# A change to a kernel

A Trainium2 kernel in raw Bass. Each change is traced through the code before it is run; then its result is given, and at the end why.

## The inputs

The reference program's inputs, by name, type and shape:

~~~text
x: float32 [8, 512, 512]
ctx_1024: float32 [8, 120, 512]
mask_Bx1xSxS2_ik1: int32 [8, 1, 512, 120]
L0_xattn_wq: float32 [512, 512]
L0_xattn_bq: float32 [512]
L0_xattn_wk: float32 [512, 512]
L0_xattn_bk: float32 [512]
L0_xattn_wv: float32 [512, 512]
L0_xattn_bv: float32 [512]
L0_xattn_wo: float32 [512, 512]
L0_xattn_bo: float32 [512]
L0_ffn_w1: float32 [2048, 512]
L0_ffn_b1: float32 [2048]
L0_ffn_w2: float32 [512, 2048]
L0_ffn_b2: float32 [512]
~~~

## The kernel

This version passes the check below. Parts that the changes do not touch are left out, as marked.

~~~python
from contextlib import ExitStack
import concourse.bass as bass
from concourse import mybir
# ... lines 4 to 9 stand in the diff
P = 128
LN_EPS = 1e-5
RMS_EPS = 1e-5
QUANT_FLOOR = 1e-5
QMAX = 127.0
MASKED_SCORE = 1e-9
MAGIC = 12582912.0
def xattn_bitffn_kernel(nc, x, ctx_in, mask, wq, bq, wk, bk, wv, bv, wo, bo, w1, b1, w2, b2, out):
    NB, S, D = x.shape
    S2 = ctx_in.shape[1]
    F = w1.shape[0]
    HD = 32
    HG = P // HD
    G = D // P
    T = S // P
    KD = D // P
    KF = F // P
    U = G * T
    CH = 512
    FC = F // CH
# ... lines 30 to 32 left out
    with ExitStack() as stack:
        def sb(name, shape, dt=F32):
            return stack.enter_context(nc.sbuf_tensor(name, shape, dt))
# ... lines 36 to 39 left out
        ident = sb("ident", [P, P])
        ident_b = sb("ident_b", [P, P], BF16)
        ones = sb("ones", [P, P])
        neg_half = sb("neg_half", [P, T])
# ... lines 44 to 79 stand in the diff
        bn1 = sb("bn1", [P, T, 6])
        mv1 = sb("mv1", [P, T, 2])
# ... lines 82 to 85 left out
        ln2 = sb("ln2", [P, 5, T])
        y = sb("y", [P, T, D])
# ... lines 88 to 105 stand in the diff
            wo_full x2_ready ln2_part ln2_stats ln2_math
            y_ready y_abs y_scales y_magic qx_ready x2b2_ready
            f_full f_evac gelu_done sq_done h_abs h_rms h_scales h_magic qh_ready""".split()
# ... lines 109 to 115 stand in the diff
                   f_full=8 * T, f_evac=8 * T, gelu_done=T, sq_done=T, h_abs=T, h_rms=2 * T, h_scales=4 * T,
                   h_magic=T, qh_ready=T)
        credit = dict(f_evac=2, qh_ready=2, out0=16, out1=16)
        def wait(eng, name, batch, k):
            v = batch * per[name] + (k + credit.get(name, 0))
            if not isinstance(v, int) or v > 0:
                eng.wait_ge(s[name], v)
# ... lines 123 to 128 left out
        QO = [("q", 0), ("q", 1), ("q", 2), ("o", 0), ("q", 3), ("o", 1), ("o", 2), ("o", 3)]
        FU = []
        for t in range(T + 1):
            if t < T:
                FU += [("xT", t, 0)] + [("z", t, c) for c in range(FC)]
# ... lines 134 to 172 stand in the diff
                    wait(sp, "f_evac", b, FU.index(("y", t, 0)) + 1)
# ... lines 174 to 198 stand in the diff
                return ps_f[n % 2]
            def ffn_xT(b, t):
                wait(pe, "qx_ready", b, t + 1)
                bank = f_bank(b, ("xT", t, 0))[:].bitcast(BF16)
                for k in range(KD):
                    last = nc.tensor.transpose(bank[:, k * P:(k + 1) * P], q_x[:, t, k * P:(k + 1) * P], ident_b[:])
                last.then_inc(s["f_full"], 1)
            def ffn_up(b, t):
                wait(pe, "f_evac", b, FU.index(("xT", t, 0)) + 1)
# ... lines 208 to 214 stand in the diff
                wait(pe, "qh_ready", b, t + 1)
                for j in range(2):
# ... lines 217 to 230 stand in the diff
                if piece == 1:
                    ffn_xT(b, t)
                elif piece == 2:
                    ffn_up(b, t)
                    if t > 0:
# ... lines 236 to 254 stand in the diff
                    last.then_inc(s["pt_full"], 1)
            def before_units(a, first):
                wait(pe, "ctx_loaded", a, 16)
                wait(pe, "x2_ready", a - 1, 3)
                for k in range(KD):
                    last = nc.tensor.transpose(ps_s[0][:, k * S2:(k + 1) * S2], ctx_s[:, k * P:(k + 1) * P],
# ... lines 261 to 267 stand in the diff
                if first:
                    pe.wait_ge(s["wk_in"], 16)
                    pe.wait_ge(s["wv_in"], 16)
                for g in range(G):
                    for k in range(KD):
                        last = nc.tensor.matmul(ps_s[1][:, g * S2:(g + 1) * S2], wk_s[:, k, g * P:(g + 1) * P],
                                                ctxT[:, k], start=(k == 0), stop=(k == KD - 1))
                last.then_inc(s["kv_full"], 1)
                for k in range(KD):
                    last = nc.tensor.matmul(ps_s[0][0:S2, :], ctxT[:, k], wv_s[:, k], start=(k == 0),
                                            stop=(k == KD - 1))
                last.then_inc(s["kv_full"], 1)
            def scores(a, u):
                g, t = divmod(u, T)
                if u == 0:
                    wait(pe, "kv_evac", a, 3)
                elif u >= 2:
                    wait(pe, "exp_done", a, u - 1)
                if t == 0:
                    wait(pe, "qo_evac", a, QO.index(("q", g)) + 1)
                nc.tensor.matmul(ps_s[u % 2][:, 0:GK], qT[:, g, t * P:(t + 1) * P], kblk[:, g],
                                 start=True, stop=True).then_inc(s["sc_full"], 1)
            def transpose_probs(a, u):
# ... lines 291 to 296 stand in the diff
                last.then_inc(s["pt_full"], 1)
# ... lines 298 to 303 stand in the diff
                    last = nc.tensor.matmul(ps_a[n % 2][i * HD:(i + 1) * HD, :], v_s[:, h * HD:(h + 1) * HD],
                                            probT[0:S2, g % 2, i], start=True, stop=True)
# ... lines 306 to 322 stand in the diff
                if attention:
                    before_units(a, first)
                for u in range(U):
                    g, t = divmod(u, T)
                    if attention:
# ... lines 328 to 333 stand in the diff
                        if u >= 2:
# ... lines 335 to 340 stand in the diff
                    if more:
                        transpose_xn(a + 1, (0, 1))
                    attend(a, G - 1)
                    if more:
                        transpose_xn(a + 1, (2, 3))
                    project_out(a, (0, 1), first)
                if ffn:
                    ffn_hT(b, T - 1)
                    ffn_down(b, T - 1)
                if attention:
# ... lines 351 to 370 stand in the diff
                step(b)
            step(NB - 2, more=False)
            step(NB - 1, attention=False)
        @block.scalar
        def _(act):
# ... lines 376 to 382 stand in the diff
                                   ps_t[n % 2][0:S2, :].rearrange("p (h q) -> p h q", h=HG)
                                   ).then_inc(s["pt_evac"], 1)
            def evac_qo(a, what, g):
                n = QO.index((what, g))
                wait(act, "qo_full", a, n + 1)
                if what == "q":
# ... lines 389 to 395 stand in the diff
                    last = nc.scalar.activation(prob[:, u % 3, i * S2:(i + 1) * S2],
                                                ps_s[u % 2][:, i * S2:(i + 1) * S2], ACT.Exp,
                                                bias=nmax[:, u % 4, i:i + 1], accum_out=psums[:, u % 4, i:i + 1])
                last.then_inc(s["exp_done"], 1)
            def gelu(b, t):
# ... lines 401 to 409 stand in the diff
                for u in range(U):
                    g, t = divmod(u, T)
                    if attention:
# ... lines 413 to 418 stand in the diff
                        if u >= 2:
# ... lines 420 to 425 stand in the diff
                    if more:
                        evac_pt(a + 1, 0)
                        evac_pt(a + 1, 1)
                    evac_qo(a, "o", G - 1)
                    if more:
# ... lines 431 to 440 stand in the diff
            step(NB - 1, attention=False)
# ... lines 442 to 475 stand in the diff
                v.bn_stats(out=bn1[:, t], in_=xn[:, t]).then_inc(s["ln1_part"], 1)
                wait_apart(dve, "ln1_part", a, t + 1)
                v.bn_aggr(out=mv1[:, t], in_=bn1[:, t]).then_inc(s["ln1_stats"], 1)
            def ln1_apply(a, t):
                wait(dve, "ln1_rstd", a, 1)
                v.tensor_scalar(xn[:, t], xn[:, t], mv1[:, t, 0:1], rstd1[:, t:t + 1], ALU.subtract, ALU.mult
# ... lines 482 to 488 stand in the diff
                              ).then_inc(s["kv_evac"], 1)
                wait(dve, "kv_full", a, 2)
                for i in range(HG):
                    r = slice(i * HD, (i + 1) * HD)
                    last = v.tensor_tensor(kblk[r, :, i], ps_s[1][r, 0:G * S2].rearrange("p (g c) -> p g c", g=G),
# ... lines 494 to 500 stand in the diff
                if u == 0:
                    wait(dve, "hidden_ready", a, 1)
                wait_apart(dve, "sc_full", a, u + 1)
                v.copy_predicated(sc, hidden_key[:, t].unsqueeze(1).to_broadcast([P, HG, S2]),
                                  masked_c[:].unsqueeze(2).to_broadcast([P, HG, S2])).then_inc(s["sc_masked"], 1)
                wait(dve, "sc_masked", a, u + 1)
                v.tensor_reduce(out=nmax[:, u % 4], in_=sc, op=ALU.max, axis=AX_X, negate=True
                                ).then_inc(s["sc_max"], 1)
# ... lines 509 to 521 stand in the diff
                v.bn_aggr(out=mv2[:, t], in_=bn2[:, t]).then_inc(s["ln2_stats"], 1)
            def quantize_x(b):
                wait(dve, "ln2_math", b, 2)
                wait(dve, "out0", b, 0)
                wait(dve, "out1", b, 0)
# ... lines 527 to 529 left out
                for t in range(T):
                    wait(dve, "y_ready", b, t + 1)
                    v.tensor_reduce(out=yq[:, 0, t:t + 1], in_=y[:, t], op=ALU.max, axis=AX_X,
                                    apply_absolute_value=True).then_inc(s["y_abs"], 1)
                wait(dve, "y_abs", b, T)
                wait(dve, "ln2_math", b, 6)
                v.tensor_tensor(yq[:, 1], yq[:, 0], ln2[:, 4], ALU.mult).then_inc(s["y_scales"], 1)
                wait(dve, "y_scales", b, 1)
                v.tensor_scalar(yq[:, 1], yq[:, 1], QUANT_FLOOR, None, ALU.max).then_inc(s["y_scales"], 1)
                wait(dve, "y_scales", b, 2)
                v.reciprocal(yq[:, 2], yq[:, 1]).then_inc(s["y_scales"], 1)
                v.tensor_scalar(y_deq[:], yq[:, 1], w_deq[:, 0:1], None, ALU.mult).then_inc(s["y_scales"], 1)
                wait(dve, "y_scales", b, 4)
                v.tensor_tensor(yq[:, 3], yq[:, 2], ln2[:, 4], ALU.mult).then_inc(s["y_scales"], 1)
                wait(dve, "y_scales", b, 5)
                v.tensor_scalar(yq[:, 3], yq[:, 3], QMAX, None, ALU.mult).then_inc(s["y_scales"], 1)
# ... lines 546 to 549 left out
            def f_bank(b, use):
                n = FU.index(use)
                wait(dve, "f_full", b, n + 1)
# ... lines 553 to 559 stand in the diff
                for c in range(FC):
                    bank = f_bank(b, ("z", t, c))
# ... lines 562 to 564 left out
            def quantize_h(b, t):
                wait(dve, "gelu_done", b, t + 1)
                v.tensor_reduce(out=hs[:, 3, t:t + 1], in_=hid[:, t % 2], op=ALU.max, axis=AX_X,
                                apply_absolute_value=True).then_inc(s["h_abs"], 1)
# ... lines 569 to 573 left out
                v.reciprocal(hs[:, 5, t:t + 1], hs[:, 4, t:t + 1]).then_inc(s["h_scales"], 1)
# ... lines 575 to 581 left out
                v.tensor_scalar(hid[:, t % 2], hid[:, t % 2], hs[:, 6, t:t + 1], MAGIC, ALU.mult, ALU.add
                                ).then_inc(s["h_magic"], 1)
# ... lines 584 to 590 stand in the diff
                if t == 0:
                    wait(dve, "x2b2_ready", b, 1)
                v.scalar_tensor_tensor(y[:, t], bank[:], h_deq[:, t:t + 1], y[:, t], ALU.mult, ALU.add
                                       ).then_inc(s["f_evac"], 1)
            def ffn_piece(b, u):
                t, piece = divmod(u, 4)
# ... lines 597 to 600 left out
                elif piece == 2:
                    evac_up(b, t)
                    if t > 0:
# ... lines 604 to 610 stand in the diff
                    evac_kv(a)
                if ffn:
                    quantize_x(b)
                for u in range(U):
                    if attention:
                        softmax_max(a, u)
                        if u >= 1:
                            softmax_inv(a, u - 1)
                        if next_ln and 8 <= u < 12:
# ... lines 620 to 640 stand in the diff
            v.memset(pinv[:], 0.0).then_inc(s["out1"], credit["out1"])
            v.memset(kblk[:], 0.0).then_inc(s["kblk_zero"], 1)
            for t in range(T):
# ... lines 644 to 656 stand in the diff
            step(NB - 1, attention=False)
        @block.gpsimd
        def _(pool):
            gp = nc.gpsimd
            def ln1_math(a):
                wait_apart(pool, "ln1_stats", a, T)
                gp.tensor_scalar(veps1[:], mv1[:, :, 1], LN_EPS, 1.0, ALU.add, ALU.mult).then_inc(s["ln1_veps"], 1)
                wait(pool, "ln1_veps", a, 1)
# ... lines 665 to 671 stand in the diff
                gp.tensor_scalar(ln2[:, 0], mv2[:, :, 1], LN_EPS, 1.0, ALU.add, ALU.mult).then_inc(s["ln2_math"], 1)
                wait(pool, "ln2_math", b, 1)
                gp.tensor_tensor(ln2[:, 1], ln2[:, 0], neg_half[:], ALU.pow).then_inc(s["ln2_math"], 1)
                wait(pool, "ln2_math", b, 2)
                gp.tensor_tensor(ln2[:, 2], mv2[:, :, 1], ln2[:, 1], ALU.mult).then_inc(s["ln2_math"], 1)
                wait(pool, "ln2_math", b, 3)
                gp.tensor_tensor(ln2[:, 3], ln2[:, 2], ln2[:, 1], ALU.mult).then_inc(s["ln2_math"], 1)
                wait_apart(pool, "ln2_math", b, 4)
                gp.tensor_scalar(ln2[:, 3], ln2[:, 3], RMS_EPS, 1.0, ALU.add, ALU.mult).then_inc(s["ln2_math"], 1)
                wait(pool, "ln2_math", b, 5)
                gp.tensor_tensor(ln2[:, 4], ln2[:, 3], neg_half[:], ALU.pow).then_inc(s["ln2_math"], 1)
            def round_x(b):
# ... lines 684 to 687 left out
                gp.tensor_tensor(y[:], x2[:], b2_row[:].unsqueeze(1).to_broadcast([P, T, D]), ALU.add
                                 ).then_inc(s["x2b2_ready"], 1)
# ... lines 690 to 694 left out
            def rms_h(b, t):
# ... lines 696 to 699 left out
                gp.tensor_tensor(hs[:, 2, t:t + 1], hs[:, 1, t:t + 1], neg_half[:, 0:1], ALU.pow
# ... lines 701 to 719 stand in the diff
                        rms_h(b, u // 4 - 1)
                    if ffn and u % 4 == 1 and u > 1:
                        round_h(b, u // 4 - 1)
            gp.memset(ident[:], 0.0).then_inc(s["consts_pool"], 1)
# ... lines 724 to 726 left out
            pool.wait_ge(s["consts_pool"], 2)
# ... lines 728 to 738 stand in the diff
            step(NB - 2, next_ln=False)
            step(NB - 1, attention=False)
# ... lines 741 to 743 left out
def kernel(**inputs):
    import numpy as _np
# ... lines 746 to 752 stand in the diff
        arrays[f"in_{name}_dram"] = a
# ... lines 754 to 760 left out
~~~

## The check

Each version is built for the chip and then run in the instruction-level simulator with its race detector on. The run must end, and the outputs must be finite and agree with the reference within bounds. A version can fail by a data race, a semaphore race, a deadlock, NaN or inf, wrong values, a read of memory that it has not written, or a refusal by the build. The simulator fills memory that was never written with NaN and refuses most reads of bytes that still belong to an earlier tile.

## Change 1, to the kernel above

~~~diff
--- before.py
+++ after.py
@@ -4,6 +4,7 @@
 ALU = mybir.AluOpType
 ACT = mybir.ActivationFunctionType
 F32 = mybir.dt.float32
+F32R = mybir.dt.float32r
 BF16 = mybir.dt.bfloat16
 I32 = mybir.dt.int32
 AX_X = mybir.AxisListType.X
@@ -44,36 +45,37 @@
         masked_c = sb("masked_c", [P, 1])
         bq_col = sb("bq_col", [P, G])
         bk_col = sb("bk_col", [P, G])
-        bv_row = sb("bv_row", [P, D])
+        bv_col = sb("bv_col", [P, G])
         bo_row = sb("bo_row", [P, D])
         b1_row = sb("b1_row", [P, F])
         b2_row = sb("b2_row", [P, D])
-        wq_s = sb("wq_s", [P, KD, D])
+        wq_h = sb("wq_h", [P, KD, D], F32R)
+        wq_l = sb("wq_l", [P, KD, D], F32R)
+        wo_h = sb("wo_h", [P, KD, D], F32R)
+        wo_l = sb("wo_l", [P, KD, D], F32R)
         wk_s = sb("wk_s", [P, KD, D])
         wv_s = sb("wv_s", [P, KD, D])
-        wo_s = sb("wo_s", [P, KD, D])
         w1T = sb("w1T", [P, KD, F], BF16)
         w2T = sb("w2T", [P, KF, D], BF16)
         w_abs = sb("w_abs", [P, 2, 4])
         w_mean = sb("w_mean", [P, 2])
         w_inv = sb("w_inv", [P, 2])
         w_deq = sb("w_deq", [P, 2])
-        stage = sb("stage", [P, KD * F])
-        hid = stage[:, 0:2 * F].rearrange("p (r f) -> p r f", r=2)
-        probT = stage[:, 2 * F:4 * F].rearrange("p (r h s) -> p r h s", r=2, h=HG)
-        x_res = sb("x_res", [P, T, D])
+        hid = sb("hid", [P, 2, F])
+        probT = sb("probT", [P, 2, HG, S])
         x2 = sb("x2", [P, T, D])
         xn = sb("xn", [P, T, D])
-        xnT = sb("xnT", [P, KD, S])
+        xnT_h = sb("xnT_h", [P, KD, S], F32R)
+        xnT_l = sb("xnT_l", [P, KD, S], F32R)
         ctx_s = sb("ctx_s", [S2, D])
-        ctxT = sb("ctxT", [P, KD, S2])
         kblk = sb("kblk", [P, G, HG, S2])
         v_s = sb("v_s", [S2, D])
-        mask_s = sb("mask_s", [P, T, S2], I32)
         hidden_key = sb("hidden_key", [P, T, S2], I32)
         qT = sb("qT", [P, G, S])
         prob = sb("prob", [P, 3, GK])
-        oT = qT
+        ctxT = prob[:, 2].rearrange("p (k c) -> p k c", k=KD)
+        oT_h = sb("oT_h", [P, G, S], F32R)
+        oT_l = sb("oT_l", [P, G, S], F32R)
         nmax = sb("nmax", [P, 4, HG])
         psums = sb("psums", [P, 4, HG])
         pinv = sb("pinv", [P, 4, HG])
@@ -88,18 +90,18 @@
         yq = sb("yq", [P, 4, T])
         y_deq = sb("y_deq", [P, T])
         q_x = sb("q_x", [P, T, D], BF16)
-        q_xT = sb("q_xT", [P, 2, KD, P], BF16)
+        q_xT = sb("q_xT", [P, KD, P], BF16)
         hs = sb("hs", [P, 7, T])
         h_deq = sb("h_deq", [P, T])
-        q_h = sb("q_h", [P, 2, F], BF16)
-        q_hT = sb("q_hT", [P, 2, KF, P], BF16)
+        q_h = sb("q_h", [P, F], BF16)
+        q_hT = sb("q_hT", [P, KF, P], BF16)
         ps_s = [psum(f"ps_s{i}", [P, CH]) for i in range(2)]
         ps_t = [psum(f"ps_t{i}", [P, CH]) for i in range(2)]
         ps_a = [psum(f"ps_a{i}", [P, CH]) for i in range(2)]
         ps_f = [psum(f"ps_f{i}", [P, CH]) for i in range(2)]
-        names = """wq_in wk_in wv_in wo_in w1_in w2_in bias_in bias_col_in x_loaded res_loaded ctx_loaded mask_loaded out0 out1
+        names = """wq_in wk_in wv_in wo_in piece0_in piece1_in wq_high wq_split wo_high wo_split bias_in bias_col_in x_loaded res_loaded ctx_loaded mask_loaded out0 out1
             consts_pool consts_dve waits_over bias_ready
-            w_abs_done w_sum_full w_scaled w_clipped w_magic wT_full wT_evac w_stats kblk_zero
+            w_abs_done w_sum_full w_clipped w_magic wT_full wT_evac w_stats kblk_zero xT_low oT_low
             ln1_part ln1_stats ln1_veps ln1_rstd xn_ready xres_ready hidden_ready
             kv_full kv_evac pt_full pt_evac qo_full qo_evac
             sc_full sc_masked sc_max exp_done inv_ready prob_ready
@@ -109,7 +111,7 @@
         s = {n: sem(n) for n in names}
         per = dict(x_loaded=16, res_loaded=16, ctx_loaded=16, mask_loaded=16, out0=32, out1=32,
                    ln1_part=T, ln1_stats=T, ln1_veps=1, ln1_rstd=1, xn_ready=T, xres_ready=1, hidden_ready=1,
-                   kv_full=3, kv_evac=3, pt_full=KD + U, pt_evac=KD + U, qo_full=2 * G, qo_evac=2 * G,
+                   kv_full=3, kv_evac=3, pt_full=KD + U, pt_evac=KD + U, qo_full=2 * G, qo_evac=2 * G, xT_low=KD, oT_low=G,
                    sc_full=U, sc_masked=U, sc_max=U, exp_done=U, inv_ready=U, prob_ready=U,
                    wo_full=T, x2_ready=T, ln2_part=T, ln2_stats=T, ln2_math=6,
                    y_ready=T, y_abs=T, y_scales=6, y_magic=T, qx_ready=T, x2b2_ready=1,
@@ -134,39 +136,57 @@
             if t > 0:
                 FU += [("hT", t - 1, 0), ("hT", t - 1, 1), ("y", t - 1, 0)]
         x_v = x.rearrange("b (t p) d -> b p t d", p=P)
+        w1_v = w1.rearrange("(j c p) d -> j p c d", p=P, c=KF // 4)
+        w2_v = w2.rearrange("(j p) f -> j p f", p=P)
+        WP = 4
         mask_v = mask.rearrange("b o (t p) k -> (b o) p t k", p=P)
         out_v = out.rearrange("b (t p) d -> b t p d", p=P)
         block = stack.enter_context(nc.Block())
         @block.sync
         def _(sp):
             sp.dma_start(xn[:], x_v[0]).then_inc(s["x_loaded"], 16)
-            sp.dma_start(x_res[:], x_v[0]).then_inc(s["res_loaded"], 16)
             sp.dma_start(ctx_s[:], ctx_in[0]).then_inc(s["ctx_loaded"], 16)
-            sp.dma_start(mask_s[:], mask_v[0]).then_inc(s["mask_loaded"], 16)
-            for name, w, dst in (("wk_in", wk, wk_s), ("wv_in", wv, wv_s), ("wq_in", wq, wq_s)):
+            sp.dma_start(y[:], wq.rearrange("(k p) n -> p k n", p=P)).then_inc(s["wq_in"], 16)
+            for v, dst in ((bq, bq_col), (bk, bk_col), (bv, bv_col)):
+                sp.dma_start(dst[:], v.rearrange("(g p) -> p g", p=P), allow_slow_non_contiguous=True
+                             ).then_inc(s["bias_col_in"], 16)
+            for name, w, dst in (("wk_in", wk, wk_s), ("wv_in", wv, wv_s)):
                 sp.dma_start(dst[:], w.rearrange("(k p) n -> p k n", p=P)).then_inc(s[name], 16)
-            sp.dma_start(stage[:].rearrange("p (c d) -> p c d", c=KF),
-                         w1.rearrange("(c p) d -> p c d", p=P)).then_inc(s["w1_in"], 16)
-            for v, dst in ((bv, bv_row), (bo, bo_row), (b1, b1_row), (b2, b2_row)):
+            sp.dma_start(hidden_key[:], mask_v[0]).then_inc(s["mask_loaded"], 16)
+            def load_piece(n):
+                if 2 <= n < 2 * WP + 2:
+                    sp.wait_ge(s["w_abs_done"], n - 1)
+                elif n >= 2:
+                    sp.wait_ge(s["wT_full"], 4 * (n - 2 * WP - 1))
+                m, j = divmod(n % (2 * WP), WP)
+                if m == 0:
+                    dst, src = hid[:, n % 2].rearrange("p (c d) -> p c d", d=D), w1_v[j]
+                else:
+                    dst, src = hid[:, n % 2], w2_v[j]
+                sp.dma_start(dst, src).then_inc(s[f"piece{n % 2}_in"], 16)
+            load_piece(0)
+            load_piece(1)
+            sp.wait_ge(s["wq_split"], 1)
+            sp.dma_start(y[:], wo.rearrange("(k p) n -> p k n", p=P)).then_inc(s["wo_in"], 16)
+            for v, dst in ((bo, bo_row), (b1, b1_row), (b2, b2_row)):
                 sp.dma_start(dst[:], v.rearrange("(a d) -> a d", a=1).to_broadcast([P, v.shape[0]])
                              ).then_inc(s["bias_in"], 16)
-            sp.dma_start(wo_s[:], wo.rearrange("(k p) n -> p k n", p=P)).then_inc(s["wo_in"], 16)
-            sp.wait_ge(s["wT_full"], KD * FC)
-            sp.dma_start(stage[:].rearrange("p (c f) -> p c f", c=KD),
-                         w2.rearrange("(c p) f -> p c f", p=P)).then_inc(s["w2_in"], 16)
+            sp.dma_start(x2[:], x_v[0]).then_inc(s["res_loaded"], 16)
+            for n in range(2, 4 * WP):
+                load_piece(n)
             def prefetch(a):
                 wait(sp, "kv_full", a, 1)
                 sp.dma_start(ctx_s[:], ctx_in[bass.ds(a + 1, 1)].rearrange("a k d -> (a k) d")
                              ).then_inc(s["ctx_loaded"], 16)
-                wait(sp, "hidden_ready", a, 1)
-                sp.dma_start(mask_s[:], mask_v[bass.ds(a + 1, 1)].rearrange("a p t k -> (a p) t k")
-                             ).then_inc(s["mask_loaded"], 16)
                 wait(sp, "pt_full", a, KD)
                 sp.dma_start(xn[:], x_v[bass.ds(a + 1, 1)].rearrange("a p t d -> (a p) t d")
                              ).then_inc(s["x_loaded"], 16)
+                wait(sp, "sc_masked", a, U)
+                sp.dma_start(hidden_key[:], mask_v[bass.ds(a + 1, 1)].rearrange("a p t k -> (a p) t k")
+                             ).then_inc(s["mask_loaded"], 16)
             def prefetch_residual(a):
-                wait(sp, "x2_ready", a, T)
-                sp.dma_start(x_res[:], x_v[bass.ds(a + 1, 1)].rearrange("a p t d -> (a p) t d")
+                wait(sp, "x2b2_ready", a, 1)
+                sp.dma_start(x2[:], x_v[bass.ds(a + 1, 1)].rearrange("a p t d -> (a p) t d")
                              ).then_inc(s["res_loaded"], 16)
             def store(b):
                 for t in range(T):
@@ -174,25 +194,39 @@
                     sp.dma_start(out_v[bass.ds(b, 1), t].rearrange("a p d -> (a p) d"), y[:, t]
                                  ).then_inc(s[f"out{t % 2}"], 16)
             prefetch(0)
-            prefetch_residual(0)
             with sp.Fori(0, NB - 2) as b:
+                prefetch_residual(b)
                 prefetch(b + 1)
                 store(b)
-                prefetch_residual(b + 1)
+            prefetch_residual(NB - 2)
             store(NB - 2)
             store(NB - 1)
             wait(sp, "out0", NB - 1, per["out0"])
             wait(sp, "out1", NB - 1, per["out1"])
         @block.tensor
         def _(pe):
-            def transpose_weights(base, blocks):
-                for n, ins in enumerate(blocks):
-                    n += base
-                    if n >= 2:
-                        pe.wait_ge(s["wT_evac"], n - 1)
-                    for j, w in enumerate(ins):
-                        last = nc.tensor.transpose(ps_f[n % 2][:, j * P:(j + 1) * P], w, ident[:])
+            def sum_weights():
+                pe.wait_ge(s["w_abs_done"], 2 * WP)
+                nc.tensor.matmul(ps_f[0][:, 0:2 * WP], ones[:], w_abs[:].rearrange("p m j -> p (m j)"),
+                                 start=True, stop=True).then_inc(s["w_sum_full"], 1)
+            def transpose_piece(n):
+                m, j = divmod(n, WP)
+                pe.wait_ge(s["w_magic"], n + 1)
+                for q in range(4):
+                    i = 4 * n + q
+                    if i >= 2:
+                        pe.wait_ge(s["wT_evac"], i - 1)
+                    else:
+                        pe.wait_ge(s["w_stats"], 1)
+                    for c in range(4):
+                        col = c * D + q * P if m == 0 else (4 * q + c) * P
+                        last = nc.tensor.transpose(ps_f[i % 2][:, c * P:(c + 1) * P], hid[:, n % 2, col:col + P],
+                                                   ident[:])
                     last.then_inc(s["wT_full"], 1)
+            def product3(bank, k, kinds, last_k):
+                for i, (a, b) in enumerate(kinds):
+                    last = nc.tensor.matmul(bank, a, b, start=(k == 0 and i == 0), stop=(last_k and i == 2))
+                return last
             def f_bank(b, use):
                 n = FU.index(use)
                 wait(pe, "f_evac", b, n - 1)
@@ -208,7 +242,7 @@
                 for c in range(FC):
                     bank = f_bank(b, ("z", t, c))
                     for k in range(KD):
-                        last = nc.tensor.matmul(bank[:], q_xT[:, t % 2, k], w1T[:, k, c * CH:(c + 1) * CH],
+                        last = nc.tensor.matmul(bank[:], q_xT[:, k], w1T[:, k, c * CH:(c + 1) * CH],
                                                 start=(k == 0), stop=(k == KD - 1))
                     last.then_inc(s["f_full"], 1)
             def ffn_hT(b, t):
@@ -217,14 +251,14 @@
                     bank = f_bank(b, ("hT", t, j))[:].bitcast(BF16)
                     for i in range(8):
                         f = 8 * j + i
-                        last = nc.tensor.transpose(bank[:, i * P:(i + 1) * P], q_h[:, t % 2, f * P:(f + 1) * P],
+                        last = nc.tensor.transpose(bank[:, i * P:(i + 1) * P], q_h[:, f * P:(f + 1) * P],
                                                    ident_b[:])
                     last.then_inc(s["f_full"], 1)
             def ffn_down(b, t):
                 wait(pe, "f_evac", b, FU.index(("hT", t, 1)) + 1)
                 bank = f_bank(b, ("y", t, 0))
                 for f in range(KF):
-                    last = nc.tensor.matmul(bank[:], q_hT[:, t % 2, f], w2T[:, f], start=(f == 0), stop=(f == KF - 1))
+                    last = nc.tensor.matmul(bank[:], q_hT[:, f], w2T[:, f], start=(f == 0), stop=(f == KF - 1))
                 last.then_inc(s["f_full"], 1)
             def ffn_piece(b, u):
                 t, piece = divmod(u, 4)
@@ -236,19 +270,27 @@
                         ffn_hT(b, t - 1)
                 elif piece == 3 and t > 0:
                     ffn_down(b, t - 1)
+            def bank_of_o(a, n):
+                what, g = QO[n - 2]
+                if what == "o":
+                    wait(pe, "oT_low", a if n >= 2 else a - 1, g + 1)
             def project_q(a, g):
                 n = QO.index(("q", g))
                 wait(pe, "qo_evac", a, n - 1)
+                bank_of_o(a, n)
                 if g == 0:
-                    wait(pe, "pt_evac", a, KD)
+                    wait(pe, "xT_low", a, KD)
                 for k in range(KD):
-                    last = nc.tensor.matmul(ps_a[n % 2][:], wq_s[:, k, g * P:(g + 1) * P], xnT[:, k],
-                                            start=(k == 0), stop=(k == KD - 1))
+                    wh, wl = wq_h[:, k, g * P:(g + 1) * P], wq_l[:, k, g * P:(g + 1) * P]
+                    last = product3(ps_a[n % 2][:], k, ((wh, xnT_h[:, k]), (wh, xnT_l[:, k]), (wl, xnT_h[:, k])),
+                                    k == KD - 1)
                 last.then_inc(s["qo_full"], 1)
             def transpose_xn(a, blocks):
                 wait(pe, "xn_ready", a, T)
                 for k in blocks:
                     wait(pe, "pt_evac", a, k - 1)
+                    if k >= 2:
+                        wait(pe, "xT_low", a, k - 1)
                     for t in range(T):
                         last = nc.tensor.transpose(ps_t[k % 2][:, t * P:(t + 1) * P], xn[:, t, k * P:(k + 1) * P],
                                                    ident[:])
@@ -261,7 +303,7 @@
                                                ident[0:S2, 0:S2])
                 last.then_inc(s["kv_full"], 1)
                 if first:
-                    pe.wait_ge(s["wq_in"], 16)
+                    pe.wait_ge(s["wq_split"], 1)
                 project_q(a, 0)
                 wait(pe, "kv_evac", a, 1)
                 wait(pe, "x2_ready", a - 1, T)
@@ -291,6 +333,8 @@
                 n = KD + u
                 wait(pe, "prob_ready", a, u + 1)
                 wait(pe, "pt_evac", a, n - 1)
+                if u < 2:
+                    wait(pe, "xT_low", a, KD)
                 for i in range(HG):
                     last = nc.tensor.transpose(ps_t[n % 2][0:S2, i * P:(i + 1) * P],
                                                prob[:, u % 3, i * S2:(i + 1) * S2], ident[:])
@@ -298,6 +342,7 @@
             def attend(a, g):
                 n = QO.index(("o", g))
                 wait(pe, "qo_evac", a, n - 1)
+                bank_of_o(a, n)
                 wait(pe, "pt_evac", a, KD + T * (g + 1))
                 for i in range(HG):
                     h = g * HG + i
@@ -306,17 +351,18 @@
                 last.then_inc(s["qo_full"], 1)
             def project_out(a, tiles, first):
                 if tiles[0] == 0:
-                    wait(pe, "qo_evac", a, 2 * G)
+                    wait(pe, "oT_low", a, G)
                     if first:
-                        pe.wait_ge(s["wo_in"], 16)
+                        pe.wait_ge(s["wo_split"], 1)
                 for t in tiles:
                     if t < 2:
                         wait(pe, "exp_done", a, U - 1 + t)
                     else:
                         wait(pe, "x2_ready", a, t - 1)
                     for k in range(KD):
-                        last = nc.tensor.matmul(ps_s[t % 2][:], oT[:, k, t * P:(t + 1) * P], wo_s[:, k],
-                                                start=(k == 0), stop=(k == KD - 1))
+                        oh, ol = oT_h[:, k, t * P:(t + 1) * P], oT_l[:, k, t * P:(t + 1) * P]
+                        last = product3(ps_s[t % 2][:], k, ((oh, wo_h[:, k]), (oh, wo_l[:, k]), (ol, wo_h[:, k])),
+                                        k == KD - 1)
                     last.then_inc(s["wo_full"], 1)
             def step(b, attention=True, ffn=True, first=False, more=True):
                 a = b + 1
@@ -328,6 +374,10 @@
                         scores(a, u)
                     if ffn:
                         ffn_piece(b, u)
+                    if first and u == U // 2:
+                        sum_weights()
+                    if first and u > U // 2:
+                        transpose_piece(u - U // 2 - 1)
                     if attention:
                         if t == 0 and g + 1 < G:
                             project_q(a, g + 1)
@@ -335,6 +385,8 @@
                             transpose_probs(a, u - 2)
                         if t == 2 and g > 0:
                             attend(a, g - 1)
+                if first:
+                    transpose_piece(2 * WP - 1)
                 if attention:
                     transpose_probs(a, U - 2)
                     transpose_probs(a, U - 1)
@@ -351,20 +403,6 @@
                     project_out(a, (2, 3), first)
             pe.wait_ge(s["consts_pool"], 2)
             pe.wait_ge(s["consts_dve"], 1)
-            for m in range(2):
-                pe.wait_ge(s["w_abs_done"], m + 1)
-                if m:
-                    pe.wait_ge(s["wT_evac"], KD * FC)
-                nc.tensor.matmul(ps_f[0][:, 0:4], ones[:], w_abs[:, m], start=True, stop=True
-                                 ).then_inc(s["w_sum_full"], 1)
-                pe.wait_ge(s["w_magic"], m + 1)
-                if m == 0:
-                    transpose_weights(0, [[stage[:, c * D + k * P:c * D + (k + 1) * P] for c in range(4 * q, 4 * q + 4)]
-                                          for k in range(KD) for q in range(FC)])
-                else:
-                    transpose_weights(KD * FC, [[stage[:, c * F + f * P:c * F + (f + 1) * P] for c in range(KD)]
-                                                for f in range(KF)])
-            pe.wait_ge(s["wT_evac"], KD * FC + KF)
             transpose_xn(0, range(KD))
             step(-1, ffn=False, first=True)
             with pe.Fori(0, NB - 2) as b:
@@ -376,7 +414,7 @@
             def evac_pt(a, n):
                 wait(act, "pt_full", a, n + 1)
                 if n < KD:
-                    nc.scalar.copy(xnT[:, n], ps_t[n % 2][:]).then_inc(s["pt_evac"], 1)
+                    nc.scalar.copy(xnT_h[:, n], ps_t[n % 2][:]).then_inc(s["pt_evac"], 1)
                 else:
                     g, t = divmod(n - KD, T)
                     nc.scalar.copy(probT[0:S2, g % 2, :, t * P:(t + 1) * P],
@@ -389,7 +427,8 @@
                     nc.scalar.activation(qT[:, g], ps_a[n % 2][:], ACT.Identity, bias=bq_col[:, g:g + 1],
                                          scale=SCALE).then_inc(s["qo_evac"], 1)
                 else:
-                    nc.scalar.copy(oT[:, g], ps_a[n % 2][:]).then_inc(s["qo_evac"], 1)
+                    nc.scalar.activation(oT_h[:, g], ps_a[n % 2][:], ACT.Identity, bias=bv_col[:, g:g + 1]
+                                         ).then_inc(s["qo_evac"], 1)
             def exps(a, u):
                 wait(act, "sc_max", a, u + 1)
                 for i in range(HG):
@@ -401,9 +440,28 @@
                 wait(act, "f_evac", b, FU.index(("z", t, FC - 1)) + 1)
                 nc.scalar.activation(hid[:, t % 2], hid[:, t % 2], ACT.Gelu).then_inc(s["gelu_done"], 1)
                 wait(act, "gelu_done", b, t + 1)
-                nc.scalar.activation(q_h[:, t % 2], hid[:, t % 2], ACT.Square, accum_out=hs[:, 0, t:t + 1]
+                wait(act, "f_full", b, FU.index(("hT", t - 1, 1)) + 1 if t > 0 else 0)
+                nc.scalar.activation(q_h[:], hid[:, t % 2], ACT.Square, accum_out=hs[:, 0, t:t + 1]
                                      ).then_inc(s["sq_done"], 1)
-            def step(b, attention=True, ffn=True, more=True):
+            def sum_abs(n):
+                act.wait_ge(s[f"piece{n % 2}_in"], 16 * (n // 2 + 1))
+                if n:
+                    act.wait_ge(s["w_abs_done"], n)
+                m, j = divmod(n, WP)
+                nc.scalar.activation(q_h[:], hid[:, n % 2], ACT.Abs, accum_out=w_abs[:, m, j:j + 1]
+                                     ).then_inc(s["w_abs_done"], 1)
+            def evac_piece(n):
+                m, j = divmod(n, WP)
+                for q in range(4):
+                    i = 4 * n + q
+                    act.wait_ge(s["wT_full"], i + 1)
+                    if m == 0:
+                        dst, src = w1T[:, q, j * CH:(j + 1) * CH], ps_f[i % 2][:]
+                    else:
+                        dst = w2T[:, 4 * q:4 * q + 4, j * P:(j + 1) * P]
+                        src = ps_f[i % 2][:].rearrange("p (c d) -> p c d", c=4)
+                    nc.scalar.activation(dst, src, ACT.Copy, bias=-MAGIC).then_inc(s["wT_evac"], 1)
+            def step(b, attention=True, ffn=True, more=True, first=False):
                 a = b + 1
                 if attention:
                     evac_qo(a, "q", 0)
@@ -413,6 +471,13 @@
                         exps(a, u)
                     if ffn and t == 3:
                         gelu(b, g)
+                    if first and u < U // 2:
+                        sum_abs(u)
+                    if first and u == U // 2:
+                        act.wait_ge(s["wo_in"], 16)
+                        nc.scalar.copy(wo_h[:], y[:]).then_inc(s["wo_high"], 1)
+                    if first and u > U // 2:
+                        evac_piece(u - U // 2 - 1)
                     if attention:
                         if t == 0 and g + 1 < G:
                             evac_qo(a, "q", g + 1)
@@ -420,6 +485,8 @@
                             evac_pt(a, KD + u - 2)
                         if t == 2 and g > 0:
                             evac_qo(a, "o", g - 1)
+                if first:
+                    evac_piece(2 * WP - 1)
                 if attention:
                     evac_pt(a, KD + U - 2)
                     evac_pt(a, KD + U - 1)
@@ -431,10 +498,11 @@
                         evac_pt(a + 1, 2)
                         evac_pt(a + 1, 3)
             act.wait_ge(s["bias_ready"], 1)
-            act.wait_ge(s["wT_full"], KD * FC + KF)
             for k in range(KD):
                 evac_pt(0, k)
-            step(-1, ffn=False)
+            act.wait_ge(s["wq_in"], 16)
+            nc.scalar.copy(wq_h[:], y[:]).then_inc(s["wq_high"], 1)
+            step(-1, ffn=False, first=True)
             with act.Fori(0, NB - 2) as b:
                 step(b)
             step(NB - 2, more=False)
@@ -442,34 +510,33 @@
         @block.vector
         def _(dve):
             v = nc.vector
-            def prepare_weights(m, w_in, n_evac):
-                dve.wait_ge(s[w_in], 16)
-                v.tensor_reduce(out=w_abs[:, m], in_=stage[:].rearrange("p (a b) -> p a b", a=4), op=ALU.add, axis=AX_X,
-                                apply_absolute_value=True).then_inc(s["w_abs_done"], 1)
-                dve.wait_ge(s["w_sum_full"], m + 1)
-                v.tensor_reduce(out=w_mean[:, m:m + 1], in_=ps_f[0][:, 0:4], op=ALU.add, axis=AX_X
+            def weight_scales():
+                dve.wait_ge(s["w_sum_full"], 1)
+                v.tensor_reduce(out=w_mean[:], in_=ps_f[0][:, 0:2 * WP].rearrange("p (m j) -> p m j", m=2), op=ALU.add,
+                                axis=AX_X).then_inc(s["w_stats"], 1)
+                dve.wait_ge(s["w_stats"], 1)
+                v.tensor_scalar(w_mean[:], w_mean[:], 1.0 / (D * F), QUANT_FLOOR, ALU.mult, ALU.max
                                 ).then_inc(s["w_stats"], 1)
-                dve.wait_ge(s["w_stats"], 4 * m + 1)
-                v.tensor_scalar(w_mean[:, m:m + 1], w_mean[:, m:m + 1], 1.0 / (D * F), QUANT_FLOOR, ALU.mult, ALU.max
-                                ).then_inc(s["w_stats"], 1)
-                dve.wait_ge(s["w_stats"], 4 * m + 2)
-                v.reciprocal(w_inv[:, m:m + 1], w_mean[:, m:m + 1]).then_inc(s["w_stats"], 1)
-                v.tensor_scalar(w_deq[:, m:m + 1], w_mean[:, m:m + 1], 1.0 / QMAX, None, ALU.mult
-                                ).then_inc(s["w_stats"], 1)
-                dve.wait_ge(s["w_stats"], 4 * m + 4)
-                v.tensor_scalar(stage[:], stage[:], w_inv[:, m:m + 1], 1.0, ALU.mult, ALU.min
+                dve.wait_ge(s["w_stats"], 2)
+                v.reciprocal(w_inv[:], w_mean[:]).then_inc(s["w_stats"], 1)
+                v.tensor_scalar(w_deq[:], w_mean[:], 1.0 / QMAX, None, ALU.mult).then_inc(s["w_stats"], 1)
+                dve.wait_ge(s["w_stats"], 4)
+            def quantize_piece(n):
+                m = n // WP
+                dve.wait_ge(s[f"piece{n % 2}_in"], 16 * (WP + n // 2 + 1))
+                v.tensor_scalar(hid[:, n % 2], hid[:, n % 2], w_inv[:, m:m + 1], 1.0, ALU.mult, ALU.min
                                 ).then_inc(s["w_clipped"], 1)
-                dve.wait_ge(s["w_clipped"], m + 1)
-                v.tensor_scalar(stage[:], stage[:], -1.0, MAGIC, ALU.max, ALU.add).then_inc(s["w_magic"], 1)
-                for n in range(n_evac):
-                    i = m * KD * FC + n
-                    dve.wait_ge(s["wT_full"], i + 1)
-                    if m == 0:
-                        k, q = divmod(n, FC)
-                        dst = w1T[:, k, q * CH:(q + 1) * CH]
-                    else:
-                        dst = w2T[:, n]
-                    v.tensor_scalar(dst, ps_f[i % 2][:], -MAGIC, None, ALU.add).then_inc(s["wT_evac"], 1)
+                dve.wait_ge(s["w_clipped"], n + 1)
+                v.tensor_scalar(hid[:, n % 2], hid[:, n % 2], -1.0, MAGIC, ALU.max, ALU.add).then_inc(s["w_magic"], 1)
+            def xT_low(a, k):
+                wait(dve, "pt_evac", a, k + 1)
+                v.tensor_tensor(xnT_l[:, k], ps_t[k % 2][:], xnT_h[:, k].bitcast(F32), ALU.subtract
+                                ).then_inc(s["xT_low"], 1)
+            def oT_low(a, g):
+                n = QO.index(("o", g))
+                wait(dve, "qo_evac", a, n + 1)
+                v.scalar_tensor_tensor(oT_l[:, g], ps_a[n % 2][:], bv_col[:, g:g + 1], oT_h[:, g].bitcast(F32),
+                                       ALU.add, ALU.subtract).then_inc(s["oT_low"], 1)
             def ln1_stats(a, t):
                 if t == 0:
                     wait(dve, "x_loaded", a, 16)
@@ -482,7 +549,7 @@
                                 ).then_inc(s["xn_ready"], 1)
             def hide(a):
                 wait(dve, "mask_loaded", a, 16)
-                v.tensor_scalar(hidden_key[:], mask_s[:], 0.0, None, ALU.is_equal).then_inc(s["hidden_ready"], 1)
+                v.tensor_scalar(hidden_key[:], hidden_key[:], 0.0, None, ALU.is_equal).then_inc(s["hidden_ready"], 1)
             def evac_kv(a):
                 wait(dve, "kv_full", a, 1)
                 v.tensor_copy(ctxT[:], ps_s[0][:, 0:KD * S2].rearrange("p (k c) -> p k c", k=KD)
@@ -494,7 +561,7 @@
                                            bk_col[r].unsqueeze(2).to_broadcast([HD, G, S2]), ALU.add)
                 last.then_inc(s["kv_evac"], 1)
                 wait(dve, "kv_full", a, 3)
-                v.tensor_tensor(v_s[:], ps_s[0][0:S2, :], bv_row[0:S2], ALU.add).then_inc(s["kv_evac"], 1)
+                v.tensor_copy(v_s[:], ps_s[0][0:S2, :]).then_inc(s["kv_evac"], 1)
             def softmax_max(a, u):
                 g, t = divmod(u, T)
                 sc = ps_s[u % 2][:, 0:GK].rearrange("p (h c) -> p h c", h=HG)
@@ -509,13 +576,11 @@
             def softmax_inv(a, u):
                 wait(dve, "exp_done", a, u + 1)
                 v.reciprocal(pinv[:, u % 4], psums[:, u % 4]).then_inc(s["inv_ready"], 1)
-            def residual(a, t, ffn):
+            def residual(a, t):
                 wait(dve, "wo_full", a, t + 1)
                 if t == 0:
                     wait(dve, "xres_ready", a, 1)
-                    if ffn:
-                        wait(dve, "x2b2_ready", a - 1, 1)
-                v.tensor_tensor(x2[:, t], ps_s[t % 2][:], x_res[:, t], ALU.add).then_inc(s["x2_ready"], 1)
+                v.tensor_tensor(x2[:, t], ps_s[t % 2][:], x2[:, t], ALU.add).then_inc(s["x2_ready"], 1)
                 wait(dve, "x2_ready", a, t + 1)
                 v.bn_stats(out=bn2[:, t], in_=x2[:, t]).then_inc(s["ln2_part"], 1)
                 wait_apart(dve, "ln2_part", a, t + 1)
@@ -553,7 +618,7 @@
                 return ps_f[n % 2]
             def evac_xT(b, t):
                 bank = f_bank(b, ("xT", t, 0))[:].bitcast(BF16)
-                v.tensor_copy(q_xT[:, t % 2], bank[:, 0:KD * P].rearrange("p (k q) -> p k q", k=KD)
+                v.tensor_copy(q_xT[:], bank[:, 0:KD * P].rearrange("p (k q) -> p k q", k=KD)
                               ).then_inc(s["f_evac"], 1)
             def evac_up(b, t):
                 wait(dve, "qh_ready", b, t - 1)
@@ -584,7 +649,7 @@
             def evac_hT(b, t):
                 for j in range(2):
                     bank = f_bank(b, ("hT", t, j))[:].bitcast(BF16)
-                    v.tensor_copy(q_hT[:, t % 2, 8 * j:8 * j + 8], bank.rearrange("p (k q) -> p k q", k=8)
+                    v.tensor_copy(q_hT[:, 8 * j:8 * j + 8], bank.rearrange("p (k q) -> p k q", k=8)
                                   ).then_inc(s["f_evac"], 1)
             def evac_down(b, t):
                 bank = f_bank(b, ("y", t, 0))
@@ -604,7 +669,7 @@
                         evac_hT(b, t - 1)
                 elif piece == 3 and t > 0:
                     evac_down(b, t - 1)
-            def step(b, attention=True, ffn=True, next_ln=True):
+            def step(b, attention=True, ffn=True, next_ln=True, first=False):
                 a = b + 1
                 if attention:
                     hide(a)
@@ -620,21 +685,36 @@
                             ln1_stats(a + 1, u - 8)
                         if next_ln and 12 <= u < 16:
                             ln1_apply(a + 1, u - 12)
+                        if u % T == 2 and u > T:
+                            oT_low(a, u // T - 1)
                     if ffn:
                         ffn_piece(b, u)
+                    if first and u == U // 2:
+                        dve.wait_ge(s["wo_high"], 1)
+                        v.tensor_tensor(wo_l[:], y[:], wo_h[:].bitcast(F32), ALU.subtract).then_inc(s["wo_split"], 1)
+                        weight_scales()
+                    if first and u >= U // 2:
+                        quantize_piece(u - U // 2)
                 if attention:
                     softmax_inv(a, U - 1)
                 if ffn:
                     quantize_h(b, T - 1)
                 if attention:
-                    residual(a, 0, ffn)
-                    residual(a, 1, ffn)
+                    if next_ln:
+                        xT_low(a + 1, 0)
+                        xT_low(a + 1, 1)
+                    oT_low(a, G - 1)
+                    if next_ln:
+                        xT_low(a + 1, 2)
+                        xT_low(a + 1, 3)
+                    residual(a, 0)
+                    residual(a, 1)
                 if ffn:
                     evac_hT(b, T - 1)
                     evac_down(b, T - 1)
                 if attention:
-                    residual(a, 2, ffn)
-                    residual(a, 3, ffn)
+                    residual(a, 2)
+                    residual(a, 3)
             v.memset(ones[:], 1.0).then_inc(s["consts_dve"], 1)
             v.memset(masked_c[:], MASKED_SCORE).then_inc(s["f_evac"], credit["f_evac"])
             v.memset(nmax[:], 0.0).then_inc(s["out0"], credit["out0"])
@@ -644,13 +724,15 @@
                 ln1_stats(0, t)
             for t in range(T):
                 ln1_apply(0, t)
-            dve.wait_ge(s["bias_col_in"], 32)
+            for k in range(KD):
+                xT_low(0, k)
+            dve.wait_ge(s["bias_col_in"], 48)
             v.tensor_scalar(bq_col[:], bq_col[:], SCALE, None, ALU.mult).then_inc(s["bias_ready"], 1)
-            prepare_weights(0, "w1_in", KD * FC)
-            prepare_weights(1, "w2_in", KF)
-            dve.wait_ge(s["bias_in"], 64)
+            dve.wait_ge(s["wq_high"], 1)
+            v.tensor_tensor(wq_l[:], y[:], wq_h[:].bitcast(F32), ALU.subtract).then_inc(s["wq_split"], 1)
             dve.wait_ge(s["kblk_zero"], 1)
-            step(-1, ffn=False)
+            step(-1, ffn=False, first=True)
+            dve.wait_ge(s["bias_in"], 48)
             with dve.Fori(0, NB - 2) as b:
                 step(b)
             step(NB - 2, next_ln=False)
@@ -665,7 +747,7 @@
                 gp.tensor_tensor(rstd1[:], veps1[:], neg_half[:], ALU.pow).then_inc(s["ln1_rstd"], 1)
             def add_bo(a):
                 wait(pool, "res_loaded", a, 16)
-                gp.tensor_tensor(x_res[:], x_res[:], bo_row[:].unsqueeze(1).to_broadcast([P, T, D]), ALU.add
+                gp.tensor_tensor(x2[:], x2[:], bo_row[:].unsqueeze(1).to_broadcast([P, T, D]), ALU.add
                                  ).then_inc(s["xres_ready"], 1)
             def ln2_math(b):
                 wait_apart(pool, "ln2_stats", b, T)
@@ -701,19 +783,18 @@
                                  ).then_inc(s["h_rms"], 1)
             def round_h(b, t):
                 wait_apart(pool, "h_magic", b, t + 1)
-                gp.tensor_scalar(q_h[:, t % 2], hid[:, t % 2], 1.0, -MAGIC, ALU.mult, ALU.add
+                gp.tensor_scalar(q_h[:], hid[:, t % 2], 1.0, -MAGIC, ALU.mult, ALU.add
                                  ).then_inc(s["qh_ready"], 1)
             def step(b, attention=True, ffn=True, next_ln=True):
                 a = b + 1
                 if ffn:
                     ln2_math(b)
-                if attention:
-                    add_bo(a)
-                if ffn:
                     round_x(b)
                 for u in range(1, U + 2):
                     if attention and u <= U:
                         normalize(a, u - 1)
+                    if attention and u == 6:
+                        add_bo(a)
                     if attention and next_ln and u == 12:
                         ln1_math(a + 1)
                     if ffn and u % 4 == 0:
@@ -728,11 +809,9 @@
             gp.tensor_copy(ident_b[:], ident[:]).then_inc(s["consts_pool"], 1)
             gp.memset(neg_half[:], -0.5).then_inc(s["consts_pool"], 1)
             gp.memset(hs[:, 6], 0.0).then_inc(s["qh_ready"], credit["qh_ready"])
-            pool.dma_start(bq_col[:], bq.rearrange("(g p) -> p g", p=P), allow_slow_non_contiguous=True).then_inc(s["bias_col_in"], 16)
-            pool.dma_start(bk_col[:], bk.rearrange("(g p) -> p g", p=P), allow_slow_non_contiguous=True).then_inc(s["bias_col_in"], 16)
             pool.wait_ge(s["consts_pool"], 4)
             ln1_math(0)
-            pool.wait_ge(s["bias_in"], 64)
+            pool.wait_ge(s["bias_in"], 48)
             step(-1, ffn=False)
             with pool.Fori(0, NB - 2) as b:
                 step(b)
@@ -746,7 +825,7 @@
     import concourse.bacc as _bacc
     from concourse import mybir as _mybir
     from concourse.bass_utils import run_bass_kernel_spmd as _run
-    nc = _bacc.Bacc("TRN2", target_bir_lowering=False, num_devices=1)
+    nc = _bacc.Bacc("TRN2", target_bir_lowering=False, num_devices=1, dynamic_dma_scratch_size=1024)
     arrays, args = {}, []
     for name in _INS:
         a = _np.ascontiguousarray(inputs[name])
~~~

### Trace

1. The diff, in order.
   - New F32R dtype.
   - Buffers: `wq_h/wq_l`, `wo_h/wo_l`, `xnT_h/xnT_l` and `oT_h/oT_l` replace single fp32 copies. `stage` becomes `hid` and `probT`. `x_res` folds into `x2`, `mask_s` into `hidden_key`, and `ctxT` into `prob[:, 2]`. `q_xT`, `q_h` and `q_hT` become single.
   - Semaphores: `piece0_in`, `piece1_in`, `wq_high`, `wq_split`, `wo_high`, `wo_split`, `xT_low`, `oT_low`.
   - SP: weight pieces streamed by `load_piece`, prefetches reordered, residual loaded into `x2`.
   - PE: `sum_weights`, `transpose_piece`, `product3`, `bank_of_o`. The weight block before the loop is removed.
   - ACT: `sum_abs`, `evac_piece`, high-part copies, the bias in `evac_qo`, a new wait in `gelu`.
   - DVE: `weight_scales`, `quantize_piece`, `xT_low`, `oT_low`, in-place `hide`, `residual`.
   - Pool: `add_bo` moves to u == 6, and the DMA scratch size becomes 1024.

2. Space. The sum depends on S2, which the inputs give as 120. The slices `ps_s[u % 2][:, 0:GK]` and `ps_s[0][0:S2, :]` fit that, and the scratch is lowered to 1024 bytes. The total is not formed here, so this stays open with little weight.

3. Operands. F32R tiles are written by ACT and DVE and read by TensorE with both operands F32R. DVE reads them through `.bitcast(F32)` with one PSUM input, `ps_t` or `ps_a`. The Trainium skill's PSUM page allows at most one PSUM tensor input on VectorE, and each instruction has one.

4. The `ps_a` banks. QO is q0 q1 q2 o0 q3 o1 o2 o3. `bank_of_o` for n = 5 looks at QO[3] = o0 and waits `oT_low` 1. For n = 7 it looks at QO[5] = o1 and waits 2. For n = 0 and 1 the index -2 or -1 gives o2 or o3 of batch a-1, needing counts 3 and 4. DVE issues `oT_low` at u = 6, 10, 14 and once after the loop, as ACT does `evac_qo` for o0 to o3. Does any bank get rewritten while DVE reads it? These waits close it.

5. The `ps_t` banks. `transpose_xn` for k = 2 waits `pt_evac` 1 and `xT_low` 1, and k = 3 waits 2 of each. The first probability transposes, u < 2, wait `xT_low` 4. Both readers, ACT and DVE, are covered.

6. `q_h` single. `gelu(t)` waits for f_full of ("hT", t-1, 1) before Square writes `q_h`. For t = 0 it waits `b * 8T`, the whole previous batch. PE reaches hT(t-1) at u = 4t+2, before ACT's u = 4t+3. Closed.

7. `ps_f` between the weights and the FFN. The removed `pe.wait_ge(s["wT_evac"], KD * FC + KF)` held PE until the last evacuation. ACT now issues `evac_piece(7)` before `evac_pt(a, KD + U - 2)`, whose increment PE awaits in `transpose_xn(1, ...)` (pt_evac 19). The PSUM page gives the ScalarE queue as strict FIFO, so the banks and `w1T`/`w2T` are settled before step 0.

8. Piece counts. Loads 0, 2, 4, 6, 8 bring `piece0_in` to 80, and `quantize_piece(0)` waits 16*(4+0+1) = 80. Load 9 waits `w_abs_done` 8. Load 10 waits `wT_full` 4*(10-9) = 4, which is piece 0 transposed out of slot 0. Load 15 waits 24. The slot numbers agree.

9. The order on SP during step(-1). After the loads into `y` and `x2`, the queue runs `for n in range(2, 4 * WP): load_piece(n)`, n = 2 to 15, and only afterwards reaches `prefetch(0)`. Batch 1's `xn` load is inside `prefetch(0)`. So the second increment of `x_loaded`, from 16 to 32, stands behind load 10, which needs `wT_full` >= 4.

10. Who produces `wT_full` 4? PE's `transpose_piece(0)` at u = 9, after `pe.wait_ge(s["w_magic"], 1)`. `w_magic` comes from `quantize_piece(0)`, which DVE issues at u = U // 2 = 8.

11. What does DVE meet before that at u = 8? In the body, `softmax_max(0, 8)` and `softmax_inv(0, 7)` come first, then `if next_ln and 8 <= u < 12: ln1_stats(a + 1, u - 8)`. The call is `step(-1, ffn=False, first=True)`, so next_ln stays True and a = 0. This runs `ln1_stats(1, 0)`, whose first line is `wait(dve, "x_loaded", a, 16)`. With per 16 and no credit for this name, v = 1*16 + 16 = 32.

12. Could anything else bring `x_loaded` to 32? The only loads of `xn` are the opening one, worth 16, and those in `prefetch`. No other queue issues one. Could DVE pass the wait? VectorE is strict FIFO on the skill's page, and the wait is in its own stream ahead of `weight_scales` and `quantize_piece(0)`.

13. Could SP run ahead of the wait? Loads 2 to 9 proceed, since `w_abs_done` reaches 8 by ACT's `sum_abs(0..7)` at u = 0 to 7. Load 10 takes the `elif` branch and stops SP at `wT_full` 4. The cycle is: DVE u = 8 waits for `x_loaded` 32; SP waits for `wT_full` 4; PE u = 9 waits for `w_magic` 1; DVE owes `w_magic` after its blocked wait. Data and timing play no part.

14. Was this cycle open earlier? Formerly both weight matrices were finished before DVE entered step(-1), so SP reached `prefetch(0)` with no dependence on a later DVE step. Interleaving the pieces into the units made it.

15. Is an earlier stop possible? `wo_high` needs `wo_in` at ACT u = 8; the load follows `wq_split`, which DVE issues before its step, and reaches `y` without trouble. Up to u = 8 waits are met. Pool's `bias_in` 48 is met by three loads.

16. Forecast. The bank handovers and slot counts hold. The cycle through `x_loaded`, `wT_full` and `w_magic` binds on every schedule in the first step, before any output is stored. Only the unformed space total could stop it sooner, so a deadlock is expected.

Verdict before the run: it deadlocks (chance of passing: 3 in 100).

### Result

The version deadlocked.

~~~text
DeadlockException: Deadlock detected!
simulate(): machine quiescent with 11 timeline(s) still parked — deadlock:
  Core 0: ACT waits for DVE, DVE waits for ACT.
  The program has branches, so an instruction said to be still to come may never run.
  Core 0: ACT is stuck at I-2306 (EventSemaphore, just before kernel.py:417): bias_ready (Sem121) is 0 and must be >= 1. DVE I-3029 (TensorScalarPtr, kernel.py:730) would add 1, but comes 4 instructions after I-3021, where DVE is stuck.
  Core 0: DVE is stuck at I-3021 (TensorTensor, kernel.py:533): pt_evac (Sem142) is 0 and must be >= 1. ACT I-2307 (TensorCopy, kernel.py:417) would add 1, but comes 2 instructions after I-2306, where ACT is stuck; 59 more instructions would add to it.
  Core 0: PL is stuck at I-4256 (EventSemaphore, just before kernel.py:775): bias_in (Sem110) is 0 and must be >= 48. SP I-65 (DMACopy, kernel.py:172) would add 16, but comes 1 instruction after I-64, where SP is stuck; 2 more instructions would add to it.
  Core 0: PE is stuck at I-214 (EventSemaphore, just before kernel
~~~

## Trying a fix

ACT waits for `bias_ready` 1 before `evac_pt(0, k)`; DVE waits at kernel.py:533 for `pt_evac` 1, in the added `xT_low(0, k)` loop placed ahead of its `bias_ready` increment. Each owes the other; PL and SP wait behind them. The PE line is cut. `evac_pt` uses no bias, so ACT's wait belongs after it. Two sibling cycles stand behind: steps 9 to 13's `x_loaded` cycle, cured by issuing batch 1's inputs before load 2 and the mask load separately; and DVE's `oT_low` at u = 6, before `ffn_piece`. PE issues `attend(a, 0)` only after `ffn_up(b, 1)`, whose third z bank waits for the first one's evacuation, behind DVE's wait. `oT_low` must follow `ffn_piece`.

~~~diff
--- before.py
+++ after.py
@@ -173,6 +173,4 @@
                              ).then_inc(s["bias_in"], 16)
             sp.dma_start(x2[:], x_v[0]).then_inc(s["res_loaded"], 16)
-            for n in range(2, 4 * WP):
-                load_piece(n)
             def prefetch(a):
                 wait(sp, "kv_full", a, 1)
@@ -182,4 +180,5 @@
                 sp.dma_start(xn[:], x_v[bass.ds(a + 1, 1)].rearrange("a p t d -> (a p) t d")
                              ).then_inc(s["x_loaded"], 16)
+            def prefetch_mask(a):
                 wait(sp, "sc_masked", a, U)
                 sp.dma_start(hidden_key[:], mask_v[bass.ds(a + 1, 1)].rearrange("a p t k -> (a p) t k")
@@ -195,7 +194,11 @@
                                  ).then_inc(s[f"out{t % 2}"], 16)
             prefetch(0)
+            for n in range(2, 4 * WP):
+                load_piece(n)
+            prefetch_mask(0)
             with sp.Fori(0, NB - 2) as b:
                 prefetch_residual(b)
                 prefetch(b + 1)
+                prefetch_mask(b + 1)
                 store(b)
             prefetch_residual(NB - 2)
@@ -498,7 +501,7 @@
                         evac_pt(a + 1, 2)
                         evac_pt(a + 1, 3)
-            act.wait_ge(s["bias_ready"], 1)
             for k in range(KD):
                 evac_pt(0, k)
+            act.wait_ge(s["bias_ready"], 1)
             act.wait_ge(s["wq_in"], 16)
             nc.scalar.copy(wq_h[:], y[:]).then_inc(s["wq_high"], 1)
@@ -686,8 +689,8 @@
                         if next_ln and 12 <= u < 16:
                             ln1_apply(a + 1, u - 12)
-                        if u % T == 2 and u > T:
-                            oT_low(a, u // T - 1)
                     if ffn:
                         ffn_piece(b, u)
+                    if attention and u % T == 2 and u > T:
+                        oT_low(a, u // T - 1)
                     if first and u == U // 2:
                         dve.wait_ge(s["wo_high"], 1)
~~~

ACT can now supply `pt_evac`, SP reaches the second `xn` load without `wT_full`, and DVE frees the FFN banks before waiting for attention. `kv_full` 1 and `pt_full` 4 need no later piece, and the mask load still waits for all 16 masked scores. No count or space total changes. The remaining risk is a hidden race, a left-out line or a numerical error in the many parts that have not yet run. Chance of passing: 77 in 100.

The patched version passed the check.

The pass confirms that the patched program ends with values in bounds; it was not run on a chip. The patch cures the `bias_ready` cycle. The `x_loaded` and `oT_low` hunks were not tested alone and rest on the code. `prefetch(0)` before load 2 stands earlier than needed. It could stand between loads 9 and 10.

## Why change 1 failed

Each engine runs its own stream in order, so two waits whose increments stand later in each other's streams never end. The rule comes from the code and the message; the Trainium skill's PSUM page states strict FIFO for the ScalarE and VectorE queues, so a chip would hang too. In the passing kernel ACT waited first as well, but DVE needed no increment from ACT before its `bq_col` multiply.

The trace in hindsight. The outcome was reached by a wrong cause: steps 9 to 13 decided it through `x_loaded`, `wT_full` and `w_magic`, and the run never got that far. Step 7 examined the removed PE wait on `wT_evac`, but no step examined ACT's prologue, where the wait on `wT_full` was removed and the `bias_ready` wait beside it was left.

False:
- Step 3, "each instruction has one": the `wq_l` and `wo_l` subtractions read `y` and have no PSUM input. This did not bear on the run.
- Step 13, "Loads 2 to 9 proceed": SP stops before the bias loads, so load 2 is not issued and `sum_abs(2)` cannot run.
- Step 15, "Up to u = 8 waits are met": the first ACT wait fails. "Pool's `bias_in` 48 is met by three loads": it is 0. The `wo` load does not reach `y` "without trouble" either: it follows `wq_split`, which DVE issues only after the `xT_low` loop where it is stuck.
- Step 16, "binds on every schedule in the first step": ACT and DVE stop before it. "Only the unformed space total could stop it sooner": the cycle before `step` did.

Step 4 placed `oT_low` at u = 6, 10 and 14 and weighed only the banks, not that it stood ahead of `ffn_piece` on DVE. By the code that is a further cycle once the FFN runs beside attention, which the failing run did not reach.

The trace's own cycle follows from the code but was not run. The patched version lacks it: `prefetch(0)` now precedes loads 2 to 15, and the mask wait sits in `prefetch_mask`. Step 2's space doubt is settled, since the program was built.

To carry over. When a change adds a cross-engine consumer to a prologue, write out the prologue streams of all engines and queues that its waits lead to, and check that those waits close no cycle, whether through two streams or more, including waits that the diff leaves unchanged. Do the same for a consumer added to a loop body.
